# Ordering of the read-out buffer writes on the Vector engine in the drain groups of a pipelined GRU plus mixture-of-experts kernel

A Trainium2 kernel in raw Bass, reviewed for correctness before it was run.

## The reference

~~~python
import numpy as np
import jax
import jax.numpy as jnp
def _softmax(x, axis=-1):
    return jax.nn.softmax(x, axis=axis)
def _gelu(x):
    return jax.nn.gelu(x, approximate=True)
def _silu(x):
    return jax.nn.silu(x)
def _sigmoid(x):
    return jax.nn.sigmoid(x)
def _layernorm(x, axis=-1, eps=1e-05):
    m = jnp.mean(x, axis=axis, keepdims=True)
    v = jnp.var(x, axis=axis, keepdims=True)
    return (x - m) / jnp.sqrt(v + eps)
def _scatter_add(tgt, idx, src, axis=0):
    return tgt.at[idx].add(src)
def _segment_sum(src, seg, n):
    return jax.ops.segment_sum(src, seg, n)
kernel_name = 'mk_cond_resid_d2_seqx_r8_dc9c1e'
def setup_inputs(seed: int=0):
    np.random.seed(seed)
    _w = jnp.asarray
    def _rec_inputs():
        import jax
        import jax.numpy as jnp
        _rk = jax.random.key(seed)
        x = 0.0001044 + 1 * jax.random.normal(jax.random.fold_in(_rk, 1), (32, 128, 128), jnp.float32)
        _lenS = 128 - jax.random.randint(jax.random.fold_in(_rk, 7), (32,), 0, max(1, 128 // 4) + 1, jnp.int32)
        _lenS2 = 128 - jax.random.randint(jax.random.fold_in(_rk, 8), (32,), 0, max(1, 128 // 4) + 1, jnp.int32)
        cond_1024 = 0.00141218 + 0.997886 * jax.random.normal(jax.random.fold_in(_rk, 11), (32, 128), jnp.float32)
        return (x, cond_1024)
    x, cond_1024 = _rec_inputs()
    def _L0_cond_setup():
        import jax, jax.numpy as jnp
        import numpy as np
        B, T, C = (64, 64, 128)
        key = jax.random.key(seed)
        ks = jax.random.split(key, 17)
        s_in = 1.0 / np.sqrt(C)
        def lin(kw, kb, fan_in):
            s = 1.0 / np.sqrt(fan_in)
            W = jax.random.uniform(kw, (C, fan_in), jnp.float32, -s, s)
            b = jax.random.uniform(kb, (C,), jnp.float32, -s, s)
            return (W, b)
        Wxz, bxz = lin(ks[0], ks[1], C)
        Whz, bhz = lin(ks[2], ks[3], C)
        Wxr, bxr = lin(ks[4], ks[5], C)
        Whr, bhr = lin(ks[6], ks[7], C)
        Wxh, bxh = lin(ks[8], ks[9], C)
        Whh, bhh = lin(ks[10], ks[11], C)
        Whq, bhq = lin(ks[12], ks[13], C)
        X = jax.random.normal(ks[14], (B, T, C), jnp.float32)
        h0 = jax.random.normal(ks[15], (B, C), jnp.float32)
        return {'X': X, 'h0': h0, 'Wxz': Wxz, 'bxz': bxz, 'Whz': Whz, 'bhz': bhz, 'Wxr': Wxr, 'bxr': bxr, 'Whr': Whr, 'bhr': bhr, 'Wxh': Wxh, 'bxh': bxh, 'Whh': Whh, 'bhh': bhh, 'Whq': Whq, 'bhq': bhq}
    _L0_cond_all = _L0_cond_setup()
    _L0_cond_in = {k: v for k, v in _L0_cond_all.items() if k in ('Wxz', 'bxz', 'Whz', 'bhz', 'Wxr', 'bxr', 'Whr', 'bhr', 'Wxh', 'bxh', 'Whh', 'bhh', 'Whq', 'bhq')}
    del _L0_cond_all
    def _L1_cond_setup():
        import jax, jax.numpy as jnp
        import numpy as np
        TOP_K = 2
        N_EXPERTS = 8
        N_SHARED = 1
        EPS = 1e-09
        key = jax.random.key(seed)
        ks = jax.random.split(key, 10)
        B, T, d = (2, 256, 128)
        h_s, h_r, E = (256, 64, N_EXPERTS)
        return {'x': jax.random.normal(ks[0], (B, T, d), jnp.float32), 't_emb': jax.random.normal(ks[1], (B, d), jnp.float32), 'router_w': jax.random.normal(ks[2], (E, d), jnp.float32) * 0.01, 'router_t_w': jax.random.normal(ks[3], (E, d), jnp.float32) * 0.01, 'router_bias': jnp.zeros((E,), jnp.float32), 'sw1': jax.random.normal(ks[4], (h_s, d), jnp.float32) * 0.02, 'sw3': jax.random.normal(ks[5], (h_s, d), jnp.float32) * 0.02, 'sw2': jax.random.normal(ks[6], (d, h_s), jnp.float32) * 0.02, 'rw1': jax.random.normal(ks[7], (E, h_r, d), jnp.float32) * 0.02, 'rw2': jax.random.normal(ks[8], (E, d, h_r), jnp.float32) * 0.02}
    _L1_cond_all = _L1_cond_setup()
    _L1_cond_in = {k: v for k, v in _L1_cond_all.items() if k in ('router_w', 'router_t_w', 'router_bias', 'sw1', 'sw3', 'sw2', 'rw1', 'rw2')}
    del _L1_cond_all
    return {'x': x, 'cond_1024': cond_1024, 'L0_cond_Wxz': _L0_cond_in['Wxz'], 'L0_cond_bxz': _L0_cond_in['bxz'], 'L0_cond_Whz': _L0_cond_in['Whz'], 'L0_cond_bhz': _L0_cond_in['bhz'], 'L0_cond_Wxr': _L0_cond_in['Wxr'], 'L0_cond_bxr': _L0_cond_in['bxr'], 'L0_cond_Whr': _L0_cond_in['Whr'], 'L0_cond_bhr': _L0_cond_in['bhr'], 'L0_cond_Wxh': _L0_cond_in['Wxh'], 'L0_cond_bxh': _L0_cond_in['bxh'], 'L0_cond_Whh': _L0_cond_in['Whh'], 'L0_cond_bhh': _L0_cond_in['bhh'], 'L0_cond_Whq': _L0_cond_in['Whq'], 'L0_cond_bhq': _L0_cond_in['bhq'], 'L1_cond_router_w': _L1_cond_in['router_w'], 'L1_cond_router_t_w': _L1_cond_in['router_t_w'], 'L1_cond_router_bias': _L1_cond_in['router_bias'], 'L1_cond_sw1': _L1_cond_in['sw1'], 'L1_cond_sw3': _L1_cond_in['sw3'], 'L1_cond_sw2': _L1_cond_in['sw2'], 'L1_cond_rw1': _L1_cond_in['rw1'], 'L1_cond_rw2': _L1_cond_in['rw2']}
def reference(x, cond_1024, L0_cond_Wxz, L0_cond_bxz, L0_cond_Whz, L0_cond_bhz, L0_cond_Wxr, L0_cond_bxr, L0_cond_Whr, L0_cond_bhr, L0_cond_Wxh, L0_cond_bxh, L0_cond_Whh, L0_cond_bhh, L0_cond_Whq, L0_cond_bhq, L1_cond_router_w, L1_cond_router_t_w, L1_cond_router_bias, L1_cond_sw1, L1_cond_sw3, L1_cond_sw2, L1_cond_rw1, L1_cond_rw2):
    import jax
    import jax.numpy as jnp
    def _L0_cond_ref(X, h0, Wxz, bxz, Whz, bhz, Wxr, bxr, Whr, bhr, Wxh, bxh, Whh, bhh, Whq, bhq):
        import jax, jax.numpy as jnp
        import numpy as np
        B, T, C = (64, 64, 128)
        Xz = jnp.einsum('btc,hc->tbh', X, Wxz) + bxz
        Xr = jnp.einsum('btc,hc->tbh', X, Wxr) + bxr
        Xh = jnp.einsum('btc,hc->tbh', X, Wxh) + bxh
        def step(H, xs):
            xz, xr, xh = xs
            Z = jax.nn.sigmoid(xz + H @ Whz.T + bhz)
            R = jax.nn.sigmoid(xr + H @ Whr.T + bhr)
            H_tilda = jnp.tanh(xh + R * H @ Whh.T + bhh)
            H_new = Z * H + (1.0 - Z) * H_tilda
            Y = H_new @ Whq.T + bhq
            return (H_new, Y)
        _, Ys = jax.lax.scan(step, h0, (Xz, Xr, Xh))
        return jnp.transpose(Ys, (1, 0, 2))
    def _L1_cond_ref(x, t_emb, router_w, router_t_w, router_bias, sw1, sw3, sw2, rw1, rw2):
        import jax, jax.numpy as jnp
        import numpy as np
        TOP_K = 2
        N_EXPERTS = 8
        N_SHARED = 1
        EPS = 1e-09
        B, T, C = x.shape
        N = B * T
        x_flat = x.reshape(N, C)
        shared_out = jnp.einsum('nh,dh->nd', jax.nn.silu(x_flat @ sw1.T) * (x_flat @ sw3.T), sw2)
        t_bias = t_emb @ router_t_w.T
        t_bias_flat = jnp.broadcast_to(t_bias[:, None, :], (B, T, N_EXPERTS)).reshape(N, N_EXPERTS)
        s = jax.nn.sigmoid((x_flat @ router_w.T + t_bias_flat).astype(jnp.float32))
        sel_scores = s + router_bias
        _, topk_idx = jax.lax.top_k(sel_scores, TOP_K)
        s_sel = jnp.take_along_axis(s, topk_idx, axis=1)
        denom = jnp.sum(s_sel, axis=1, keepdims=True)
        gates = jnp.where(denom > EPS, s_sel / (denom + EPS), 1.0 / TOP_K).astype(x.dtype)
        combine = jnp.sum(gates[:, :, None] * jax.nn.one_hot(topk_idx, N_EXPERTS, dtype=x.dtype), axis=1)
        H = jax.nn.gelu(jnp.einsum('nd,ehd->enh', x_flat, rw1), approximate=False)
        O = jnp.einsum('enh,edh->end', H, rw2)
        routed_out = jnp.einsum('end,ne->nd', O, combine)
        out = (shared_out + routed_out) / (N_SHARED + TOP_K)
        return out.reshape(B, T, C)
    x = x + _L0_cond_ref(x, cond_1024, L0_cond_Wxz, L0_cond_bxz, L0_cond_Whz, L0_cond_bhz, L0_cond_Wxr, L0_cond_bxr, L0_cond_Whr, L0_cond_bhr, L0_cond_Wxh, L0_cond_bxh, L0_cond_Whh, L0_cond_bhh, L0_cond_Whq, L0_cond_bhq)
    x = x + _L1_cond_ref(x, cond_1024, L1_cond_router_w, L1_cond_router_t_w, L1_cond_router_bias, L1_cond_sw1, L1_cond_sw3, L1_cond_sw2, L1_cond_rw1, L1_cond_rw2)
    return x
_drawn_inputs = setup_inputs
def setup_inputs(seed=0):
    import zlib
    import numpy as np
    out = dict(_drawn_inputs(seed))
    spreads = {'L1_cond_router_bias': (0.0, 0.8)}
    factors = {'L0_cond_bxz': 8.0,
     'L0_cond_Whz': 3.508,
     'L0_cond_bhz': 8.0,
     'L0_cond_Wxr': 8.0,
     'L0_cond_bxr': 64.0,
     'L0_cond_Whr': 29.114,
     'L0_cond_bhr': 64.0,
     'L1_cond_router_w': 8.0,
     'L1_cond_router_t_w': 8.0,
     'L1_cond_sw1': 8.0,
     'L1_cond_sw3': 8.0,
     'L1_cond_sw2': 8.0,
     'L1_cond_rw1': 8.0,
     'L1_cond_rw2': 8.0}
    for name, (base, spread) in spreads.items():
        noise = np.random.default_rng([zlib.crc32(name.encode()), seed]).standard_normal(out[name].shape)
        drawn = base * np.exp(spread * noise) if base else spread * noise
        out[name] = jnp.asarray(drawn.astype(out[name].dtype))
    for name, factor in factors.items():
        out[name] = (out[name] * factor).astype(out[name].dtype)
    return out
~~~

## The kernel before

This version failed with a data race:

~~~text
RaceCondition: Single-core race (core 0)
WRITE(x1) without proper synchronization with prior op READ(x1) which is DVE instruction #1628, but this WRITE is only synchronized with DVE instructions through #1626.
Prior Instruction I-4211 : DVE TensorScalarPtr wait:S[out_free]>=224 out=[dt.float32@out_sb_set+256:[[512, 128], [1, 256]]] in=[dt.float32@bank_o_set:[[512, 128], [1, 256]], 0.3333333333333333, dt.float32@x1_set+256:[[512, 128], [1, 256]]] op0=AluOpType.mult reverse0=False op1=AluOpType.add reverse1=False apply_transpose=False is_tensor_scalar_addr=False is_scalar_tensor_tensor=True is_tensor_tensor_scan=False negate_second_output=False  update:S[final_done]++1
Current Instruction I-4213 : DVE TensorScalarPtr wait:S[y_done]>=16 out=[dt.float32@x1_set+256:[[512, 128], [1, 256]]] in=[dt.float32@bank_m_set:[[512, 128], [1, 256]], dt.float32@small_sb_set+128:[[161, 128], [1, 1]], dt.float32@x_ring_set+256:[[512, 128], [1, 256]]] op0=AluOpType.add reverse0=False op1=AluOpType.add reverse1=False apply_transpose=False is_tensor_scalar_addr=False is_scalar_tensor_tensor=True is_tensor_tensor_scan=False negate_second_output=False  update:S[x1_done]++1
~~~

~~~python
from contextlib import ExitStack
import concourse.bass as bass
from concourse import mybir
F32 = mybir.dt.float32
BF16 = mybir.dt.bfloat16
U32 = mybir.dt.uint32
ALU = mybir.AluOpType
ACT = mybir.ActivationFunctionType
AX_X = mybir.AxisListType.X
P = 128
B, T, C, E = 32, 128, 128, 8
GS = 8
GT = GS * B
GROUPS = T // GS
TILES = GT // P
SHARED = 2
PAIRS = 4
EPS = 1e-9
EULER = 2.718281828459045
W_Q = 0
W_SW1 = W_Q + C
W_SW3 = W_SW1 + SHARED * P
W_RW1 = W_SW3 + SHARED * P
W_SW2 = W_RW1 + PAIRS * P
W_RW2 = W_SW2 + SHARED * C
W_ROUTER = W_RW2 + PAIRS * C
W_ROUTER_T = W_ROUTER + E
W_END = W_ROUTER_T + E
S_COND = 0
S_BHQ = S_COND + P
S_RBIAS = S_BHQ + 1
S_IOTA = S_RBIAS + TILES * E
S_END = S_IOTA + TILES * E
R_KEPT, Z_KEPT, H_RESET, R_UPD, Z_UPD, RW_END = (P * i for i in range(6))
def gru_moe_program(nc: bass.Bass, x_t, w_in, w_rec, b_in, b_rec, w_moe, small, selectors, identity, out_t):
    with ExitStack() as ctx:
        def sb(name, shape, dtype=F32):
            return ctx.enter_context(nc.sbuf_tensor(name, shape, dtype))
        def sem(name):
            return ctx.enter_context(nc.semaphore(name))
        def bank(name):
            return ctx.enter_context(nc.psum_tensor(name, [P, 512], F32))
        x_ring = sb("x_ring", [P, 2, GT])
        w_in_sb = sb("w_in_sb", [P, 3 * P])
        w_rec_sb = sb("w_rec_sb", [P, 3 * P])
        w_scaled = sb("w_scaled", [P, RW_END])
        w_rest = sb("w_rest", [P, RW_END])
        w_split = sb("w_split", [P, 3, RW_END], BF16)
        moe_w = sb("moe_w", [P, W_END])
        small_sb = sb("small_sb", [P, S_END])
        sel_sb = sb("sel_sb", [3 * E, PAIRS, P], BF16)
        ident = sb("ident", [P, P], BF16)
        bias_rows = sb("bias_rows", [P, 2, 3 * P])
        bias_sum = sb("bias_sum", [P, 3 * P])
        bias_rest = sb("bias_rest", [P, 3 * P])
        bias_part = sb("bias_part", [P, 3, 3 * P], BF16)
        bias_w = sb("bias_w", [P, 3 * P], BF16)
        ones = sb("ones", [P, GT], BF16)
        table_in = sb("table_in", [P, 1])
        table_out = sb("table_out", [P, 1])
        tanh_r = sb("tanh_r", [P, B])
        tanh_z = sb("tanh_z", [P, B])
        cand = sb("cand", [P, B])
        reset = sb("reset", [P, B])
        reset_rest = sb("reset_rest", [P, B])
        reset_low = sb("reset_low", [P, B], BF16)
        kept = sb("kept", [P, B])
        kept_rest = sb("kept_rest", [P, B])
        kept_low = sb("kept_low", [P, B], BF16)
        upd = sb("upd", [P, B])
        upd_rest = sb("upd_rest", [P, B])
        upd_low = sb("upd_low", [P, B], BF16)
        g_hist = sb("g_hist", [P, 2, GT])
        x1 = sb("x1", [P, 2, GT])
        silu_tanh = sb("silu_tanh", [P, SHARED, GT])
        silu_a = sb("silu_a", [P, SHARED, GT])
        hid_s = sb("hid_s", [P, 2, SHARED, GT])
        gelu = sb("gelu", [P, PAIRS, GT])
        hid_r = sb("hid_r", [P, PAIRS, GT])
        out_sb = sb("out_sb", [P, 2, GT])
        t_bias = sb("t_bias", [P, TILES, E])
        euler = sb("euler", [P, TILES, E])
        unit = sb("unit", [P, TILES, E])
        epsilon = sb("epsilon", [P, TILES])
        neg_logit = sb("neg_logit", [P, TILES, E])
        exp_neg = sb("exp_neg", [P, TILES, E])
        one_plus = sb("one_plus", [P, TILES, E])
        score = sb("score", [P, TILES, E])
        sel_score = sb("sel_score", [P, TILES, E])
        top8 = sb("top8", [P, TILES, 8])
        top8_at = sb("top8_at", [P, TILES, 8], U32)
        first = sb("first", [P, TILES, E])
        second = sb("second", [P, TILES, E])
        mask = sb("mask", [P, TILES, E])
        chosen = sb("chosen", [P, TILES, E])
        denom = sb("denom", [P, TILES])
        denom_eps = sb("denom_eps", [P, TILES])
        inverse = sb("inverse", [P, TILES])
        gate_scale = sb("gate_scale", [P, TILES])
        even_gate = sb("even_gate", [P, TILES])
        by_score = sb("by_score", [P, TILES, E])
        by_half = sb("by_half", [P, TILES, E])
        combine = sb("combine", [P, TILES, E])
        comb_rest = sb("comb_rest", [P, TILES, E])
        comb_parts = sb("comb_parts", [P, TILES, 3, E], BF16)
        comb_t = sb("comb_t", [3 * E, GT], BF16)
        bank_r, bank_z, bank_h = bank("bank_r"), bank("bank_z"), bank("bank_h")
        work = [bank("work0"), bank("work1"), bank("work2")]
        bank_o = bank("bank_o")
        bank_m = bank("bank_m")
        y_ps = bank_m[:, 0:GT]
        score_ps = bank_m[:, GT:GT + TILES * E]
        comb_ps = bank_m[0:3 * E, 384:384 + GT // 2].bitcast(BF16)
        gru_loaded, bias_loaded, moe_loaded = sem("gru_loaded"), sem("bias_loaded"), sem("moe_loaded")
        x_loaded, out_free = [sem("x_loaded0"), sem("x_loaded1")], sem("out_free")
        setup_step, setup_done, zeroed = sem("setup_step"), sem("setup_done"), sem("zeroed")
        g_init, tb_ps_done, table_ready, moe_scaled = sem("g_init"), sem("tb_ps_done"), sem("table_ready"), sem("moe_scaled")
        r_pre, z_pre, h_pre = sem("r_pre"), sem("z_pre"), sem("h_pre")
        r_ready, z_ready, cand_ready = sem("r_ready"), sem("z_ready"), sem("cand_ready")
        reset_ready, kept_ready, upd_ready = sem("reset_ready"), sem("kept_ready"), sem("upd_ready")
        g_done = sem("g_done")
        y_done, scores_done, comb_t_done = sem("y_done"), sem("scores_done"), sem("comb_t_done")
        silu_pre, gelu_pre, out_done = sem("silu_pre"), sem("gelu_pre"), sem("out_done")
        silu_tanh_done, gelu_done, comb_copied = sem("silu_tanh_done"), sem("gelu_done"), sem("comb_copied")
        x1_done, silu_a_done, hid_s_done, hid_r_done = sem("x1_done"), sem("silu_a_done"), sem("hid_s_done"), sem("hid_r_done")
        final_done = sem("final_done")
        neg_done, score_done, top_done, top_at_done = sem("neg_done"), sem("score_done"), sem("top_done"), sem("top_at_done")
        picked_done, denom_done, inverse_done, scale_done = sem("picked_done"), sem("denom_done"), sem("inverse_done"), sem("scale_done")
        exp_done, one_plus_done, sel_done = sem("exp_done"), sem("one_plus_done"), sem("sel_done")
        constants_set, mask_done, chosen_done, denom_eps_done = sem("constants_set"), sem("mask_done"), sem("chosen_done"), sem("denom_eps_done")
        gated_done, combine_done, comb_rest_done, parts_done = sem("gated_done"), sem("combine_done"), sem("comb_rest_done"), sem("parts_done")
        def top_half(t):
            return t.bitcast(BF16)[:, 1::2]
        def over_groups(eng, group):
            group(0, 0, 0)
            group(1, 1, 1)
            with eng.Fori(1, GROUPS // 2 - 1) as pair:
                group(pair * 2, 0, None)
                group(pair * 2 + 1, 1, None)
            for k in range(GROUPS - 2, GROUPS + 2):
                group(k, k % 2, k)
        def has_steps(at):
            return at is None or at < GROUPS
        def has_next(at):
            return at is None or at < GROUPS - 1
        def has_a(at):
            return at is None or 1 <= at <= GROUPS
        def has_b(at):
            return at is None or at >= 2
        block = ctx.enter_context(nc.Block())
        @block.sync
        def _(sp):
            sp.sem_inc(out_free, 32)
            sp.dma_start(w_rec_sb[:, :], w_rec).then_inc(gru_loaded, 16)
            sp.dma_start(w_in_sb[:, :], w_in).then_inc(gru_loaded, 16)
            for g in range(2):
                sp.dma_start(x_ring[:, g, :], x_t[:, g * GT:(g + 1) * GT]).then_inc(x_loaded[g], 16)
            sp.dma_start(moe_w[:, :], w_moe).then_inc(moe_loaded, 16)
            sp.dma_start(sel_sb[:, :, :], selectors).then_inc(moe_loaded, 16)
            sp.dma_start(ident[:, :], identity).then_inc(moe_loaded, 16)
            def group(k, parity, at):
                if has_a(at) and has_next(at):
                    sp.wait_ge(x1_done, k)
                    sp.dma_start(x_ring[:, 1 - parity, :],
                                 x_t[:, bass.ds((k + 1) * GT, GT)]).then_inc(x_loaded[1 - parity], 16)
                if has_b(at):
                    sp.wait_ge(final_done, k - 1)
                    sp.dma_start(out_t[:, bass.ds((k - 2) * GT, GT)],
                                 out_sb[:, parity, :]).then_inc(out_free, 16)
            over_groups(sp, group)
            sp.wait_ge(out_free, 16 * (GROUPS + 2))
        @block.tensor
        def _(pe):
            def recur(dst, col, weights, data, part):
                for m in range(3 - part):
                    last = pe.matmul(dst[:, col:col + B], w_split[:, m, weights:weights + P], data,
                                     start=False, stop=True, skip_group_check=True)
                return last
            def project(dst, gate, parity):
                pe.matmul(dst[:, 0:GT], w_in_sb[:, gate * P:(gate + 1) * P], x_ring[:, parity, :],
                          start=True, stop=True, skip_group_check=True)
                pe.matmul(dst[:, 0:GT], bias_w[:, gate * P:(gate + 1) * P], ones[:, :],
                          start=False, stop=True, skip_group_check=True)
            def weights(col, width=P):
                return moe_w[:, col:col + width]
            def read_out(k, a):
                pe.wait_ge(g_done, k * GS)
                if not (type(k) is int and k == 1):
                    pe.wait_ge(comb_copied, k - 1)
                pe.matmul(y_ps, weights(W_Q), g_hist[:, a, :], start=True, stop=True).then_inc(y_done, 1)
            def router(k, a, tile):
                if tile == 0:
                    pe.wait_ge(x1_done, k)
                mm = pe.matmul(score_ps[:, tile * E:(tile + 1) * E], x1[:, a, tile * P:(tile + 1) * P],
                               weights(W_ROUTER, E), start=True, stop=True)
                if tile == TILES - 1:
                    mm.then_inc(scores_done, 1)
            def shared_hidden(k, a, chunk, with_b):
                if with_b:
                    pe.wait_ge(hid_r_done, (k - 2) * PAIRS + chunk + 1)
                dst = work[chunk]
                pe.matmul(dst[:, 0:GT], weights(W_SW1 + chunk * P), x1[:, a, :], start=True, stop=True)
                pe.matmul(dst[:, GT:2 * GT], weights(W_SW3 + chunk * P), x1[:, a, :],
                          start=True, stop=True).then_inc(silu_pre, 1)
            def routed_hidden(k, b, pair, with_a):
                if pair == 0:
                    pe.wait_ge(comb_copied, k - 1)
                elif pair == 1:
                    pe.wait_ge(hid_s_done, (k - 1) * SHARED)
                elif pair == 3 and with_a:
                    pe.wait_ge(hid_s_done, (k - 1) * SHARED + 1)
                elif pair == 3:
                    pe.wait_ge(hid_r_done, (k - 2) * PAIRS + 1)
                dst = work[(0, 1, 2, 0)[pair]]
                pe.matmul(dst[:, GT:2 * GT], sel_sb[:, pair, :], comb_t[:, :], start=True, stop=True)
                pe.matmul(dst[:, 0:GT], weights(W_RW1 + pair * P), x1[:, b, :],
                          start=True, stop=True).then_inc(gelu_pre, 1)
            def out_shared(k, b, chunk, with_a):
                if chunk == 0 and not with_a:
                    pe.wait_ge(final_done, k - 2)
                pe.wait_ge(hid_s_done, (k - 1) * SHARED)
                pe.matmul(bank_o[:, 0:GT], weights(W_SW2 + chunk * C), hid_s[:, b, chunk, :],
                          start=(chunk == 0), stop=False)
            def out_routed(k, pair):
                pe.wait_ge(hid_r_done, (k - 2) * PAIRS + pair + 1)
                mm = pe.matmul(bank_o[:, 0:GT], weights(W_RW2 + pair * C), hid_r[:, pair, :],
                               start=False, stop=(pair == PAIRS - 1))
                if pair == PAIRS - 1:
                    mm.then_inc(out_done, 1)
            def turn_gates(k):
                pe.wait_ge(parts_done, k)
                for tile in range(TILES):
                    mm = pe.transpose(comb_ps[:, tile * P:(tile + 1) * P],
                                      comb_parts[:, tile, :, :].rearrange("p m e -> p (m e)"), ident[:, :])
                mm.then_inc(comb_t_done, 1)
            pe.wait_ge(gru_loaded, 48)
            pe.wait_ge(setup_done, 1)
            pe.wait_ge(x_loaded[0], 16)
            for gate, dst in enumerate((bank_r, bank_z, bank_h)):
                project(dst, gate, 0)
            pe.matmul(bank_r[:, 0:B], w_rec_sb[:, 0:P], small_sb[:, S_COND:S_COND + B],
                      start=False, stop=True, skip_group_check=True).then_inc(r_pre, 1)
            pe.matmul(bank_z[:, 0:B], w_rec_sb[:, P:2 * P], small_sb[:, S_COND:S_COND + B],
                      start=False, stop=True, skip_group_check=True).then_inc(z_pre, 1)
            def group(k, parity, at):
                a, b = 1 - parity, parity
                def fill(slot):
                    if has_a(at):
                        if slot == (0, 0):
                            read_out(k, a)
                        if slot == (1, 0):
                            router(k, a, 0)
                        if slot == (1, 1):
                            router(k, a, 1)
                        if slot in ((2, 1), (3, 1)):
                            shared_hidden(k, a, slot[0] - 2, has_b(at))
                    if has_b(at):
                        if slot == (0, 1):
                            routed_hidden(k, b, 0, has_a(at))
                        if slot == (1, 1):
                            routed_hidden(k, b, 1, has_a(at))
                        if slot == (2, 0):
                            out_shared(k, b, 0, has_a(at))
                        if slot == (3, 0):
                            out_shared(k, b, 1, has_a(at))
                        if slot == (4, 0):
                            routed_hidden(k, b, 2, has_a(at))
                        if slot == (4, 1):
                            out_routed(k, 0)
                            out_routed(k, 1)
                        if slot == (5, 0):
                            routed_hidden(k, b, 3, has_a(at))
                        if slot == (6, 0):
                            out_routed(k, 2)
                        if slot == (7, 0):
                            out_routed(k, 3)
                    if has_a(at) and slot == (7, 1):
                        turn_gates(k)
                for s in range(GS):
                    nxt = ((s + 1) % GS) * B
                    if has_steps(at):
                        for part, data in enumerate((top_half(reset[:, :]), top_half(reset_rest[:, :]), reset_low[:, :])):
                            pe.wait_ge(reset_ready, (k * GS + s) * 3 + part + 1)
                            mm = recur(bank_h, s * B, H_RESET, data, part)
                        mm.then_inc(h_pre, 1)
                    if at == 0 and s == GS // 2:
                        pe.wait_ge(moe_scaled, 1)
                        pe.matmul(score_ps[:, 0:E], small_sb[:, S_COND:S_COND + P], weights(W_ROUTER_T, E),
                                  start=True, stop=True).then_inc(tb_ps_done, 1)
                    fill((s, 0))
                    if has_steps(at) and (has_next(at) or s < GS - 1):
                        pe.wait_ge(kept_ready, (k * GS + s) * 3 + 3)
                        for dst, w in ((bank_r, R_KEPT), (bank_z, Z_KEPT)):
                            for part, data in enumerate((top_half(kept[:, :]), top_half(kept_rest[:, :]), kept_low[:, :])):
                                recur(dst, nxt, w, data, part)
                        parts = (top_half(upd[:, :]), top_half(upd_rest[:, :]), upd_low[:, :])
                        for part, data in enumerate(parts):
                            pe.wait_ge(upd_ready, (k * GS + s) * 3 + part + 1)
                            mm = recur(bank_r, nxt, R_UPD, data, part)
                        mm.then_inc(r_pre, 1)
                        for part, data in enumerate(parts):
                            mm = recur(bank_z, nxt, Z_UPD, data, part)
                        mm.then_inc(z_pre, 1)
                    if has_next(at) and s == GS - 2:
                        pe.wait_ge(x_loaded[1 - parity], x_count(k, parity))
                        pe.wait_ge(r_ready, k * GS + GS)
                        project(bank_r, 0, 1 - parity)
                        pe.wait_ge(z_ready, k * GS + GS)
                        project(bank_z, 1, 1 - parity)
                    if has_next(at) and s == GS - 1:
                        pe.wait_ge(cand_ready, k * GS + GS)
                        project(bank_h, 2, 1 - parity)
                    fill((s, 1))
            def x_count(k, parity):
                return (k + 1 - (1 - parity)) * 8 + 16
            over_groups(pe, group)
        @block.scalar
        def _(act):
            act.dma_start(small_sb[:, :], small).then_inc(gru_loaded, 16)
            act.wait_ge(zeroed, 1)
            for m in range(3):
                act.dma_start(bias_rows[32 * m:32 * m + 1, 0, :], b_in).then_inc(bias_loaded, 16)
                act.dma_start(bias_rows[32 * m:32 * m + 1, 1, :], b_rec).then_inc(bias_loaded, 16)
            act.activation(table_out[:, :], table_in[:, :], ACT.Gelu).then_inc(table_ready, 1)
            def group(k, parity, at):
                def fill(slot):
                    if has_a(at):
                        if slot in ((3, 1), (4, 1)):
                            chunk = slot[0] - 3
                            act.wait_ge(silu_pre, (k - 1) * SHARED + chunk + 1)
                            act.activation(silu_tanh[:, chunk, :], work[chunk][:, 0:GT], ACT.Tanh,
                                           scale=0.5).then_inc(silu_tanh_done, 1)
                    if has_b(at):
                        pair = {(1, 1): 0, (2, 1): 1, (4, 1): 2, (5, 1): 3}.get(slot)
                        if pair is not None:
                            act.wait_ge(gelu_pre, (k - 2) * PAIRS + pair + 1)
                            act.activation(gelu[:, pair, :], work[(0, 1, 2, 0)[pair]][:, 0:GT],
                                           ACT.Gelu).then_inc(gelu_done, 1)
                for s in range(GS):
                    col = s * B
                    if has_steps(at):
                        act.wait_ge(r_pre, k * GS + s + 1)
                        act.activation(tanh_r[:, :], bank_r[:, col:col + B], ACT.Tanh, scale=0.5).then_inc(r_ready, 1)
                        act.wait_ge(z_pre, k * GS + s + 1)
                        act.activation(tanh_z[:, :], bank_z[:, col:col + B], ACT.Tanh, scale=0.5).then_inc(z_ready, 1)
                    if s == 0 and has_b(at):
                        act.wait_ge(comb_t_done, k - 1)
                        act.activation(comb_t[:, :], comb_ps, ACT.Copy).then_inc(comb_copied, 1)
                    if has_steps(at):
                        act.wait_ge(h_pre, k * GS + s + 1)
                        act.activation(cand[:, :], bank_h[:, col:col + B], ACT.Tanh).then_inc(cand_ready, 1)
                    fill((s, 1))
            over_groups(act, group)
        @block.vector
        def _(dve):
            done = [0]
            def then(ins):
                done[0] += 1
                ins.then_inc(setup_step, 1)
                dve.wait_ge(setup_step, done[0])
            dve.memset(table_in[:, :], 0.0)
            dve.memset(bias_rows[:, :, :], 0.0).then_inc(zeroed, 1)
            dve.memset(bias_w[:, :], 0.0)
            dve.memset(ones[:, :], 1.0)
            dve.wait_ge(gru_loaded, 48)
            dve.tensor_scalar(w_scaled[:, 0:3 * P], w_rec_sb[:, :], 0.25, None, ALU.mult)
            dve.tensor_scalar(g_hist[:, 1, GT - B:GT], small_sb[:, S_COND:S_COND + B], 2.0, None, ALU.mult).then_inc(g_init, 1)
            then(dve.tensor_scalar(w_scaled[:, 3 * P:5 * P], w_rec_sb[:, 0:2 * P], -0.5, None, ALU.mult))
            then(dve.tensor_copy(w_split[:, 0, :], w_scaled[:, :]))
            then(dve.tensor_tensor(w_rest[:, :], w_scaled[:, :], w_split[:, 0, :], ALU.subtract))
            then(dve.tensor_copy(w_split[:, 1, :], w_rest[:, :]))
            then(dve.tensor_tensor(w_split[:, 2, :], w_rest[:, :], w_split[:, 1, :], ALU.subtract))
            dve.wait_ge(bias_loaded, 96)
            then(dve.tensor_tensor(bias_sum[:, :], bias_rows[:, 0, :], bias_rows[:, 1, :], ALU.add))
            then(dve.tensor_copy(bias_part[:, 0, :], bias_sum[:, :]))
            then(dve.tensor_tensor(bias_rest[:, :], bias_sum[:, :], bias_part[:, 0, :], ALU.subtract))
            then(dve.tensor_copy(bias_part[:, 1, :], bias_rest[:, :]))
            then(dve.tensor_tensor(bias_part[:, 2, :], bias_rest[:, :], bias_part[:, 1, :], ALU.subtract))
            for m in range(3):
                ins = dve.tensor_copy(bias_w[32 * m:32 * m + 1, :], bias_part[32 * m:32 * m + 1, m, :])
            ins.then_inc(setup_done, 1)
            def experts_setup():
                dve.wait_ge(moe_loaded, 48)
                then(dve.tensor_scalar(moe_w[:, W_Q:W_Q + C], moe_w[:, W_Q:W_Q + C], 0.5, None, ALU.mult))
                dve.tensor_scalar(moe_w[:, W_SW2:W_RW2], moe_w[:, W_SW2:W_RW2], 0.5, None, ALU.mult).then_inc(moe_scaled, 1)
            def keep_cond_scores():
                dve.wait_ge(tb_ps_done, 1)
                for tile in range(TILES):
                    ins = dve.tensor_copy(t_bias[:, tile, :], score_ps[:, 0:E])
                then(ins)
            def group(k, parity, at):
                a, b = 1 - parity, parity
                def fill(slot):
                    if has_b(at):
                        pair = {(1, 1): 0, (2, 1): 1, (5, 1): 2, (6, 1): 3}.get(slot)
                        if pair is not None:
                            dve.wait_ge(gelu_done, (k - 2) * PAIRS + pair + 1)
                            dve.tensor_tensor(hid_r[:, pair, :], gelu[:, pair, :],
                                              work[(0, 1, 2, 0)[pair]][:, GT:2 * GT], ALU.mult).then_inc(hid_r_done, 1)
                    if has_a(at):
                        if slot == (0, 1):
                            dve.wait_ge(y_done, k)
                            dve.scalar_tensor_tensor(out=x1[:, a, :], in0=y_ps, scalar=small_sb[:, S_BHQ:S_BHQ + 1],
                                                     in1=x_ring[:, a, :], op0=ALU.add, op1=ALU.add).then_inc(x1_done, 1)
                        if slot == (2, 0):
                            dve.wait_ge(scores_done, k)
                            dve.scalar_tensor_tensor(out=neg_logit[:, :, :],
                                                     in0=score_ps.rearrange("p (t e) -> p t e", e=E), scalar=-1.0,
                                                     in1=t_bias[:, :, :], op0=ALU.mult, op1=ALU.subtract).then_inc(neg_done, 1)
                        if slot == (3, 0):
                            dve.wait_ge(one_plus_done, k)
                            dve.reciprocal(score[:, :, :], one_plus[:, :, :]).then_inc(score_done, 1)
                        if slot in ((3, 1), (4, 1)):
                            chunk = slot[0] - 3
                            if chunk == 0:
                                dve.wait_ge(sel_done, k)
                            dve.wait_ge(silu_tanh_done, (k - 1) * SHARED + chunk + 1)
                            dve.scalar_tensor_tensor(out=silu_a[:, chunk, :], in0=silu_tanh[:, chunk, :], scalar=1.0,
                                                     in1=work[chunk][:, 0:GT], op0=ALU.add, op1=ALU.mult).then_inc(silu_a_done, 1)
                        if slot in ((4, 0), (5, 0)):
                            chunk = slot[0] - 4
                            if chunk == 0:
                                dve.wait_ge(top_done, k)
                            dve.wait_ge(silu_a_done, (k - 1) * SHARED + chunk + 1)
                            dve.tensor_tensor(hid_s[:, a, chunk, :], silu_a[:, chunk, :],
                                              work[chunk][:, GT:2 * GT], ALU.mult).then_inc(hid_s_done, 1)
                        if slot == (3, 1):
                            for tile in range(TILES):
                                ins = dve.max(top8[:, tile, :], sel_score[:, tile, :])
                            ins.then_inc(top_done, 1)
                        if slot == (4, 0):
                            for tile in range(TILES):
                                ins = dve.max_index(top8_at[:, tile, :], top8[:, tile, :], sel_score[:, tile, :])
                            ins.then_inc(top_at_done, 1)
                        if slot == (4, 1):
                            dve.wait_ge(top_at_done, k)
                            iota = small_sb[:, S_IOTA:S_END].rearrange("p (t e) -> p t e", e=E)
                            for n, pick in enumerate((first, second)):
                                ins = dve.tensor_tensor(pick[:, :, :], iota, top8_at[:, :, n:n + 1].broadcast_to([P, TILES, E]),
                                                        ALU.is_equal)
                            ins.then_inc(picked_done, 1)
                        if slot == (5, 1):
                            dve.wait_ge(chosen_done, k)
                            dve.reduce_sum(denom[:, :], chosen[:, :, :], AX_X).then_inc(denom_done, 1)
                        if slot == (6, 0):
                            dve.wait_ge(denom_eps_done, k)
                            dve.reciprocal(inverse[:, :], denom_eps[:, :]).then_inc(inverse_done, 1)
                            dve.tensor_scalar(even_gate[:, :], denom[:, :], EPS, 0.5, ALU.is_le, ALU.mult)
                            dve.wait_ge(inverse_done, k)
                            dve.scalar_tensor_tensor(out=gate_scale[:, :], in0=denom[:, :], scalar=EPS,
                                                     in1=inverse[:, :], op0=ALU.is_gt, op1=ALU.mult).then_inc(scale_done, 1)
                    if has_b(at) and slot == (7, 1):
                        dve.wait_ge(out_done, k - 1)
                        dve.wait_ge(out_free, (k - 1) * 16)
                        dve.scalar_tensor_tensor(out=out_sb[:, b, :], in0=bank_o[:, 0:GT], scalar=1.0 / 3.0,
                                                 in1=x1[:, b, :], op0=ALU.mult, op1=ALU.add).then_inc(final_done, 1)
                for s in range(GS):
                    if has_steps(at):
                        t = k * GS + s
                        before = g_hist[:, parity, (s - 1) * B:s * B] if s else g_hist[:, 1 - parity, GT - B:GT]
                        if at == 0 and s == 0:
                            dve.wait_ge(g_init, 1)
                        else:
                            dve.wait_ge(g_done, t)
                        dve.wait_ge(r_ready, t + 1)
                        dve.scalar_tensor_tensor(out=reset[:, :], in0=tanh_r[:, :], scalar=1.0, in1=before,
                                                 op0=ALU.add, op1=ALU.mult).then_inc(reset_ready, 1)
                        dve.wait_ge(reset_ready, t * 3 + 1)
                        dve.tensor_tensor(reset_rest[:, :], reset[:, :], top_half(reset[:, :]), ALU.subtract).then_inc(reset_ready, 1)
                        dve.wait_ge(z_ready, t + 1)
                        dve.scalar_tensor_tensor(out=kept[:, :], in0=tanh_z[:, :], scalar=1.0, in1=before,
                                                 op0=ALU.add, op1=ALU.mult).then_inc(kept_ready, 1)
                        dve.wait_ge(reset_ready, t * 3 + 2)
                        dve.tensor_tensor(reset_low[:, :], reset_rest[:, :], top_half(reset_rest[:, :]), ALU.subtract).then_inc(reset_ready, 1)
                        dve.wait_ge(kept_ready, t * 3 + 1)
                        dve.tensor_tensor(kept_rest[:, :], kept[:, :], top_half(kept[:, :]), ALU.subtract).then_inc(kept_ready, 1)
                        dve.wait_ge(kept_ready, t * 3 + 2)
                        dve.tensor_tensor(kept_low[:, :], kept_rest[:, :], top_half(kept_rest[:, :]), ALU.subtract).then_inc(kept_ready, 1)
                    fill((s, 0))
                    if has_steps(at):
                        dve.wait_ge(cand_ready, t + 1)
                        dve.scalar_tensor_tensor(out=upd[:, :], in0=tanh_z[:, :], scalar=1.0, in1=cand[:, :],
                                                 op0=ALU.subtract, op1=ALU.mult).then_inc(upd_ready, 1)
                        dve.wait_ge(upd_ready, t * 3 + 1)
                        dve.tensor_tensor(upd_rest[:, :], upd[:, :], top_half(upd[:, :]), ALU.subtract).then_inc(upd_ready, 1)
                        dve.scalar_tensor_tensor(out=g_hist[:, parity, s * B:(s + 1) * B], in0=kept[:, :], scalar=0.5,
                                                 in1=upd[:, :], op0=ALU.mult, op1=ALU.subtract).then_inc(g_done, 1)
                        dve.wait_ge(upd_ready, t * 3 + 2)
                        dve.tensor_tensor(upd_low[:, :], upd_rest[:, :], top_half(upd_rest[:, :]), ALU.subtract).then_inc(upd_ready, 1)
                    if at == 0 and s == GS // 4:
                        experts_setup()
                    if at == 0 and s == GS - 2:
                        keep_cond_scores()
                    fill((s, 1))
            over_groups(dve, group)
        @block.gpsimd
        def _(pool):
            pool.memset(euler[:, :, :], EULER)
            pool.memset(unit[:, :, :], 1.0)
            pool.memset(epsilon[:, :], EPS).then_inc(constants_set, 1)
            pool.wait_ge(constants_set, 1)
            def group(k, parity, at):
                if not has_a(at):
                    return
                pool.wait_ge(neg_done, k)
                pool.tensor_tensor(exp_neg[:, :, :], euler[:, :, :], neg_logit[:, :, :], ALU.pow).then_inc(exp_done, 1)
                pool.wait_ge(exp_done, k)
                pool.tensor_tensor(one_plus[:, :, :], exp_neg[:, :, :], unit[:, :, :], ALU.add).then_inc(one_plus_done, 1)
                pool.wait_ge(score_done, k)
                rbias = small_sb[:, S_RBIAS:S_IOTA].rearrange("p (t e) -> p t e", e=E)
                pool.tensor_tensor(sel_score[:, :, :], score[:, :, :], rbias, ALU.add).then_inc(sel_done, 1)
                pool.wait_ge(picked_done, k)
                pool.tensor_tensor(mask[:, :, :], first[:, :, :], second[:, :, :], ALU.add).then_inc(mask_done, 1)
                pool.wait_ge(mask_done, k)
                pool.tensor_tensor(chosen[:, :, :], mask[:, :, :], score[:, :, :], ALU.mult).then_inc(chosen_done, 1)
                pool.wait_ge(denom_done, k)
                pool.tensor_tensor(denom_eps[:, :], denom[:, :], epsilon[:, :], ALU.add).then_inc(denom_eps_done, 1)
                pool.wait_ge(scale_done, k)
                for out, data, scale in ((by_score, chosen, gate_scale), (by_half, mask, even_gate)):
                    pool.tensor_tensor(out[:, :, :], data[:, :, :],
                                       scale[:, :].rearrange("p (t e) -> p t e", e=1).broadcast_to([P, TILES, E]),
                                       ALU.mult).then_inc(gated_done, 1)
                pool.wait_ge(gated_done, k * 2)
                pool.tensor_tensor(combine[:, :, :], by_score[:, :, :], by_half[:, :, :], ALU.add).then_inc(combine_done, 1)
                pool.wait_ge(combine_done, k)
                def top(t):
                    return t[:, :, :].bitcast(BF16)[:, :, 1::2]
                pool.tensor_tensor(comb_rest[:, :, :], combine[:, :, :], top(combine), ALU.subtract).then_inc(comb_rest_done, 1)
                pool.tensor_copy(comb_parts[:, :, 0, :], top(combine))
                pool.wait_ge(comb_rest_done, k)
                pool.tensor_tensor(comb_parts[:, :, 2, :], comb_rest[:, :, :], top(comb_rest), ALU.subtract)
                pool.tensor_copy(comb_parts[:, :, 1, :], top(comb_rest)).then_inc(parts_done, 1)
            over_groups(pool, group)
def kernel(x, cond_1024, L0_cond_Wxz, L0_cond_bxz, L0_cond_Whz, L0_cond_bhz, L0_cond_Wxr, L0_cond_bxr, L0_cond_Whr,
           L0_cond_bhr, L0_cond_Wxh, L0_cond_bxh, L0_cond_Whh, L0_cond_bhh, L0_cond_Whq, L0_cond_bhq,
           L1_cond_router_w, L1_cond_router_t_w, L1_cond_router_bias, L1_cond_sw1, L1_cond_sw3, L1_cond_sw2,
           L1_cond_rw1, L1_cond_rw2):
    import ml_dtypes
    import numpy as np
    import concourse.bacc as _bacc
    from concourse.bass_utils import run_bass_kernel_spmd as _run
    def arr(a):
        return np.asarray(a)
    def side_by_side(*parts):
        return np.ascontiguousarray(np.concatenate(parts, axis=1))
    rw1 = arr(L1_cond_rw1).reshape(E * 64, C).T
    sw2 = arr(L1_cond_sw2).T.reshape(SHARED, P, C).transpose(1, 0, 2).reshape(P, SHARED * C)
    rw2 = arr(L1_cond_rw2).transpose(0, 2, 1).reshape(PAIRS, P, C).transpose(1, 0, 2).reshape(P, PAIRS * C)
    iota = np.tile(np.arange(E, dtype=np.float32), (P, TILES))
    chunk_of = np.arange(P) // 64
    select = np.zeros((3, E, PAIRS, P), ml_dtypes.bfloat16)
    for pair in range(PAIRS):
        for e in range(2):
            select[:, 2 * pair + e, pair, chunk_of == e] = 1
    arrays = {
        "x_t": np.ascontiguousarray(arr(x).transpose(2, 1, 0).reshape(C, T * B)),
        "w_in": side_by_side(arr(L0_cond_Wxr).T, arr(L0_cond_Wxz).T, arr(L0_cond_Wxh).T),
        "w_rec": side_by_side(arr(L0_cond_Whr).T, arr(L0_cond_Whz).T, arr(L0_cond_Whh).T),
        "b_in": np.concatenate([arr(L0_cond_bxr), arr(L0_cond_bxz), arr(L0_cond_bxh)])[None, :],
        "b_rec": np.concatenate([arr(L0_cond_bhr), arr(L0_cond_bhz), arr(L0_cond_bhh)])[None, :],
        "w_moe": side_by_side(arr(L0_cond_Whq).T, arr(L1_cond_sw1).T, arr(L1_cond_sw3).T, rw1, sw2, rw2,
                              arr(L1_cond_router_w).T, arr(L1_cond_router_t_w).T),
        "small": side_by_side(np.tile(arr(cond_1024).T, (1, P // B)), arr(L0_cond_bhq)[:, None],
                              np.tile(arr(L1_cond_router_bias), (P, TILES)), iota),
        "selectors": select.reshape(3 * E, PAIRS, P),
        "identity": np.eye(P, dtype=ml_dtypes.bfloat16),
    }
    nc = _bacc.Bacc("TRN2", target_bir_lowering=False, num_devices=1)
    args = [nc.dram_tensor(name, a.shape, mybir.dt.from_np(a.dtype), kind="ExternalInput").ap()
            for name, a in arrays.items()]
    out_t = nc.dram_tensor("out_t", (C, T * B), F32, kind="ExternalOutput").ap()
    gru_moe_program(nc, *args, out_t)
    result = _run(nc, [arrays], core_ids=[0])
    return np.ascontiguousarray(np.asarray(result.results[0]["out_t"]).reshape(C, T, B).transpose(2, 1, 0))
~~~

## The change

The kernel runs the GRU recurrence in groups of eight steps and overlaps the expert layer of earlier groups in the gaps, with `x1` double-buffered between the read-out stage and the final sum. Two groups at the end drain the pipeline without recurrence steps. The change makes the Vector engine wait on `final_done` before it overwrites a half of `x1` in a group that has no steps. Groups with steps get that ordering from the waits inside the recurrence and are left without the extra wait.

~~~diff
--- before.py
+++ after.py
@@ -398,8 +398,10 @@
                             dve.tensor_tensor(hid_r[:, pair, :], gelu[:, pair, :],
                                               work[(0, 1, 2, 0)[pair]][:, GT:2 * GT], ALU.mult).then_inc(hid_r_done, 1)
                     if has_a(at):
                         if slot == (0, 1):
+                            if not has_steps(at):
+                                dve.wait_ge(final_done, k - 2)
                             dve.wait_ge(y_done, k)
                             dve.scalar_tensor_tensor(out=x1[:, a, :], in0=y_ps, scalar=small_sb[:, S_BHQ:S_BHQ + 1],
                                                      in1=x_ring[:, a, :], op0=ALU.add, op1=ALU.add).then_inc(x1_done, 1)
                         if slot == (2, 0):
~~~

## The check

The check is the build for the chip, then a run in the instruction-level simulator with its race detector on. The run must end, and the outputs must be finite and agree with the reference within bounds. The ways it can end:

A. it passes
B. a data race: two accesses to the same memory (SBUF, PSUM or DRAM) that nothing orders, a PSUM bank conflict among them
C. a semaphore race: a wait that different increments can meet, or an increment or clear that is not ordered with a wait and can change what the wait sees
D. deadlock or hang: instructions wait on each other for ever, whether the build finds the cycle, the simulator stops, or the run times out
E. NaN or inf turns up in an output or on the way
F. wrong values: finite, but they differ from the reference by more than the check allows
G. a read of memory that was never written or still holds another tile's data, or an access out of bounds
H. the build refuses the kernel: no space, an operand or instruction that the hardware rules do not allow, or a check of the builder such as low-precision accumulation
I. the chip stops the program with an error

## The review, before the run

**The reported race.** Group k's final sum at slot (7,1) reads `x1[:, b, :]`. Group k+1's read-out at slot (0,1) writes the same half, since `a = 1 - parity` there equals the earlier `b`. Both run on VectorE, and the Trainium skill's VectorE page on perf modes says same-engine program order does not fence data.

- At k=16 the old code knew only `y_done >= 16`. That leads back through `g_done >= 128` to the last `g_hist` write, two instructions before the final sum, which matches #1626 against #1628.
- The new line is `dve.wait_ge(final_done, k - 2)`. Finals occur in groups 2 to 15 before this point, which is 14 increments, and k-2 = 14. The count is exact and already reachable, so there is neither a short wait nor a deadlock.
- `not has_steps(at)` together with `has_a(at)` holds only at k=16. Inside the `Fori`, `at` is None, so nothing is emitted there.
- Groups with steps put `dve.wait_ge(reset_ready, t * 3 + 1)` between the two accesses. It waits on an instruction later than the final sum. The failing run got through those groups unflagged.

**Rest of group 16 (a=1, b=0).** This part deserves the least trust, because the recurrence waits are gone and the earlier run stopped at its start.

- `bank_o`: `out_shared` with `with_a` has no `final_done` wait. PE has passed `x1_done >= 16` in `router`, and that write now follows `final_done >= 14`. Safe.
- `bank_m`: the `y_ps` matmul waits `comb_copied >= 15`, so ACT has finished `comb_ps`. The router waits for `x1_done`. `turn_gates` waits for `parts_done >= 16`, which follows DVE's score read. No bank collision.
- `work[0]`: pair 0 follows `hid_r_done >= 56` from the previous `out_routed`; chunk 0 waits for 57; pair 3 waits for `hid_s_done >= 31`. Each covers both the ACT and DVE readers.
- `work[1]`: pair 1 waits for `hid_s_done >= 30`; chunk 1 waits for `hid_r_done >= 58`.
- `work[2]`: pair 2 has no wait of its own, but `out_routed(15, 2)` already waited for 55.
- `hid_r`, `hid_s`: rewritten after `out_done >= 14`, which closes PE's reads.
- `silu_a`, `top8`, `top8_at`, `denom`, `inverse`: earlier DVE reads are closed by the new wait. The new values have their own waits (`silu_a_done`, `top_done`, `top_at_done`, `inverse_done`).
- `comb_t`: ACT overwrites it after `comb_t_done >= 15`, which PE issues after its last group 15 read.
- Pool buffers: their waits never depended on recurrence steps, so group 16 repeats earlier groups.

**Group 17 (b=1 only).** PE waits `comb_copied >= 16`, `hid_s_done >= 32`, `final_done >= 15` before `bank_o`, and `hid_r_done >= 61` before pair 3 reuses `work[0]`. All these counts are produced.

**Output.** `out_free` starts at 32. The final in group 16 waits 240 = 32 + 13·16, which is the store of group 14. Group 17 waits 256. SP's last wait is 288 = 32 + 16·16. Successive stores share this semaphore, but the same pattern ran from group 4 to group 15 without a report.

**Deadlock.** In group 16 the chain is pair 0, router, pair 1, the two shared chunks, pair 2, pair 3, gates. DVE and ACT take these in compatible orders, and nothing waits on a later item.

**Numerics.**
- `g_hist` holds 2H, so weights 0.25 for `reset` and `kept` and -0.5 for `upd` are right, as is `W_Q` times 0.5.
- The 0.5 of the silu identity is folded into `W_SW2`.
- The three-part bf16 splits use six products, close to fp32. Biases use three rows of `bias_w`.
- Token order is (step, batch), so tiling `cond` four times matches `t_bias`.
- The gates follow the EPS branch.
- The remaining risk is recurrence sensitivity or a near tie in top-2.

**Shapes and build.** The diff adds only a wait with an integer operand.

A 0.83, B 0.06, C 0.02, D 0.01, E 0.01, F 0.05, G 0.01, H 0.005, I 0.005

Forecast: A

## The result

The version failed with a semaphore race.

~~~text
SemaphoreRace: DVE (I-4253) waits for semaphore $105 out_free >= 240, which can be met by SP (I-106) (incremented it to 240) and also by SP (I-108) (incremented it to 256): on hardware the wait may pass after either.
~~~

## The repair

A later version passed the same check. Against the failing version:

~~~diff
--- before.py
+++ after.py
@@ -112,7 +112,7 @@
         score_ps = bank_m[:, GT:GT + TILES * E]
         comb_ps = bank_m[0:3 * E, 384:384 + GT // 2].bitcast(BF16)
         gru_loaded, bias_loaded, moe_loaded = sem("gru_loaded"), sem("bias_loaded"), sem("moe_loaded")
-        x_loaded, out_free = [sem("x_loaded0"), sem("x_loaded1")], sem("out_free")
+        x_loaded, out_free = [sem("x_loaded0"), sem("x_loaded1")], [sem("out_free0"), sem("out_free1")]
         setup_step, setup_done, zeroed = sem("setup_step"), sem("setup_done"), sem("zeroed")
         g_init, tb_ps_done, table_ready, moe_scaled = sem("g_init"), sem("tb_ps_done"), sem("table_ready"), sem("moe_scaled")
         r_pre, z_pre, h_pre = sem("r_pre"), sem("z_pre"), sem("h_pre")
@@ -150,7 +150,8 @@
         block = ctx.enter_context(nc.Block())
         @block.sync
         def _(sp):
-            sp.sem_inc(out_free, 32)
+            for half in out_free:
+                sp.sem_inc(half, 16)
             sp.dma_start(w_rec_sb[:, :], w_rec).then_inc(gru_loaded, 16)
             sp.dma_start(w_in_sb[:, :], w_in).then_inc(gru_loaded, 16)
             for g in range(2):
@@ -166,9 +167,10 @@
                 if has_b(at):
                     sp.wait_ge(final_done, k - 1)
                     sp.dma_start(out_t[:, bass.ds((k - 2) * GT, GT)],
-                                 out_sb[:, parity, :]).then_inc(out_free, 16)
+                                 out_sb[:, parity, :]).then_inc(out_free[parity], 16)
             over_groups(sp, group)
-            sp.wait_ge(out_free, 16 * (GROUPS + 2))
+            for half in out_free:
+                sp.wait_ge(half, 16 + 16 * GROUPS // 2)
         @block.tensor
         def _(pe):
             def recur(dst, col, weights, data, part):
@@ -453,7 +455,7 @@
                                                      in1=inverse[:, :], op0=ALU.is_gt, op1=ALU.mult).then_inc(scale_done, 1)
                     if has_b(at) and slot == (7, 1):
                         dve.wait_ge(out_done, k - 1)
-                        dve.wait_ge(out_free, (k - 1) * 16)
+                        dve.wait_ge(out_free[b], (k - b) * 8)
                         dve.scalar_tensor_tensor(out=out_sb[:, b, :], in0=bank_o[:, 0:GT], scalar=1.0 / 3.0,
                                                  in1=x1[:, b, :], op0=ALU.mult, op1=ALU.add).then_inc(final_done, 1)
                 for s in range(GS):
~~~

## Why

**The fault.** Both halves of `out_sb` are stored under one semaphore, `out_free`. SP starts it with `sp.sem_inc(out_free, 32)`. From group 2 on, each group adds 16 through `out_sb[:, parity, :]).then_inc(out_free, 16)`. The store of group j therefore brings the count to 32 + 16·(j-1): 240 for group 14, 256 for group 15.

At slot (7, 1) of group 16, VectorE runs `dve.wait_ge(out_free, (k - 1) * 16)`, which is 240. It means the store of group 14, which read half 0 of `out_sb`. VectorE is about to rewrite that half.

SP never waits on `out_free` between stores. Before the store of group 15 it waits only for `final_done >= 14`, which is the sum of group 15. That sum precedes the wait of group 16 in VectorE's program, so both stores can be in flight, each adding to one counter. This is the tool's message: 240 from I-106, 256 from I-108.

**Why the earlier groups passed.** The same two-store overlap exists there, but the code holds another chain:

- While `has_a(at) and has_next(at)` holds, SP issues an `x_ring` load in group k, after the store of group k-1.
- PE waits for that load with `pe.wait_ge(x_loaded[1 - parity], x_count(k, parity))` at s = 6.
- PE's `h_pre` at s = 7 leads to ACT's `cand_ready`, which VectorE awaits before its slot (7, 1).

The last load is in group 14, after the store of group 13. It covers group 15's wait for 224, which is the store of group 13. The store of group 14 comes after that load, and groups 15 and 16 load nothing. Group 16 is thus the first wait that `out_free` alone must carry.

This fits the order of the reports, but only if the checker takes a later DMA of the same queue as evidence for an earlier one. No output shows that it does.

**What the reviewed change did.** The added `dve.wait_ge(final_done, k - 2)` removed the reported race on `x1`. The `out_free` lines are the same in both versions; the earlier run stopped before reaching this wait.

**The repair.** `out_free` becomes two semaphores. The store uses `out_free[parity]`, and the wait is `dve.wait_ge(out_free[b], (k - b) * 8)`.

- For k = 16, b = 0 the wait is 128 = 16 + 7·16, the seven stores of groups 2, 4, … 14.
- The next increment of that semaphore is the store of group 16. It waits for `final_done >= 15`, which the waiting sum itself produces, so it cannot be in flight.
- For k = 17, b = 1 the wait is again 128, the stores of groups 3, 5, … 15.

The start value is now 16 per half, and the closing wait is 16 + 16·16/2 = 144 per half, which is eight stores. Every line of the repair serves this split. It cures the fault, because each VectorE wait from group 4 on now has one store that can meet it; the waits of groups 2 and 3, for 16, are met by the start value.

**Not settled.** In the failing version, group 17 waits 256 while the store of group 16 may be in flight. That is the same fault by the code, but the run stopped first (not run).

## On a chip

Yes, in principle: the Trainium skill's DMA page says each SDMA engine adds its own +1, and that two in-flight DMAs on one semaphore can meet a wait before the first has landed. Engines ahead with the store of group 15 could bring `out_free` to 240 while another still reads half 0 for the store of group 14, and VectorE would overwrite it. No chip run is shown, and the store of group 14 has nearly two groups of time to finish, so a visible error may be rare.

## The review in hindsight

The review came to the right place and left it with this step: "Successive stores share this semaphore, but the same pattern ran from group 4 to group 15 without a report." It took silence in earlier groups as proof for group 16, without asking what kept those groups silent. It had computed "240 = 32 + 13·16, which is the store of group 14", but did not ask which other store could be in flight on that counter.

The code answers that. SP's store of group 15 waits only for `final_done >= 14`, which is met before VectorE reaches the wait for 240. The condition `if has_a(at) and has_next(at):` also shows that loads stop after group 14, so the chain through `x_loaded` and `h_pre` is missing in group 16. The review said of group 16 that "the recurrence waits are gone", yet applied that only to buffers and not to `out_free`.

Its account of the `x1` fix was right: the count 14 is exact, and the run got past that write. Forecast A with C at 0.02 was far too confident for a semaphore shared by two in-flight DMAs.

## What to carry to other kernels

For every wait on a DMA semaphore, list the DMAs on that semaphore that may be in flight at that moment. If there are two or more, a count short of all of them cannot say which one finished; give each buffer slot its own semaphore, and check that the next DMA on that semaphore is issued only after the wait has passed, or after its issuer has itself waited for the DMAs that the wait counts.
When a fix lets a run go further, check the drain groups afresh. Loads and steps that end there may have supplied ordering that a bare count does not, so silence in the steady state proves nothing for the tail.
